# A change to a kernel

A Trainium2 kernel in raw Bass. Each change is traced through the code before it is run; then its result is given, and at the end why.

## The inputs

From the reference program:

~~~python
kernel_name = 'mk_cond_resid_d4_seqx_r8_2f5918'
~~~

The reference program's inputs, by name, type and shape:

~~~text
x: float32 [32, 32, 256]
itok_Bx257_0_4111: int32 [32, 257]
itok_B_37_3939: int32 [32]
itok_B_1_198: int32 [32]
itok_B_0_7: int32 [32]
fside_8xS_0: float32 [8, 32]
L0_cond_Wq: float32 [256, 256]
L0_cond_Wk: float32 [128, 256]
L0_cond_Wv: float32 [128, 256]
L0_cond_Wo: float32 [256, 256]
L0_cond_q_norm_scale: float32 [32]
L0_cond_k_norm_scale: float32 [32]
L0_cond_k_blocks: float32 [4112, 4, 16, 32]
L0_cond_v_blocks: float32 [4112, 4, 16, 32]
L1_cond_weights: float32 [200, 32, 32]
L2_cond_weights: float32 [8, 32, 32]
L3_cond_Wg: float32 [256, 1024]
L3_cond_Wu: float32 [256, 1024]
L3_cond_Wd: float32 [1024, 256]
L3_cond_Ag: float32 [8, 256, 16]
L3_cond_Bg: float32 [8, 16, 1024]
L3_cond_Au: float32 [8, 256, 16]
L3_cond_Bu: float32 [8, 16, 1024]
L3_cond_Ad: float32 [8, 1024, 16]
L3_cond_Bd: float32 [8, 16, 256]
~~~

## The kernel

This version passes the check below. Parts that the changes do not touch are left out, as marked.

~~~python
from contextlib import ExitStack
import concourse.bass as bass
import numpy as np
from concourse import mybir
F32 = mybir.dt.float32
F16 = mybir.dt.float16
F32R = mybir.dt.float32r
I32 = mybir.dt.int32
ALU = mybir.AluOpType
ACT = mybir.ActivationFunctionType
AX = mybir.AxisListType
P = 128
B, T, D = 32, 32, 256
H, G, HD = 8, 4, 32
GS = H // G
HALF = HD // 2
BLOCK, WINDOW = 16, 128
NBLK = 257
CACHE_BLOCKS = 16 * NBLK
GB = P // T
NG = B // GB
NPAIR = NG // 2
KD = D // P
SPAN = WINDOW + T
OLD = 9
SLOTS = 11
WIDTH = SLOTS * BLOCK
BT = 8
NT = B // BT
BK = BT * OLD
BP = BT * SLOTS
BACK = WINDOW // BLOCK
WS = 3
NW = B * WS
KV = 2 * G * HD
KH = G * HD
BELEMS = G * BLOCK * HD
NEW_ROWS = B * T
TILE_ROWS = BK * BLOCK
TILE_AT = np.array([0, TILE_ROWS + B * T])
FF = 1024
NF = FF // P
NR = 128
RANK = 16
SCALE = 256.0 ** -0.5
EPS = 1e-6
THETA = 10000.0
BIG = 2.0 ** 100
TWO_PI = 2.0 * np.pi
PI_PARTS = (6.28125, 0.0019350051879882812, 3.019915981956753e-07)
MAGIC = 1.5 * 2.0 ** 23
PAIR_TOK = 2 * P
def layout(fields):
    at, where = 0, {}
    for name, n in fields:
        where[name] = (at, at + n)
        at += n
    return where, at
# ... lines 59 to 62 left out
C32, C32_N = layout([("tile", NT), ("eighth", BT), ("spread_writer", NW), ("four", NG), ("eye32", B),
                     ("spread_four", P), ("group", GB * NG), ("own", WIDTH)])
def tables():
    p = np.arange(P)
    a = np.zeros((P, C128_N), np.float32)
    def put(arr, where, name, v):
        lo, hi = where[name]
        arr[:, lo:hi] = v
# ... lines 71 to 80 left out
    half = np.arange(HALF, dtype=np.float32) / np.float32(HALF)
# ... lines 82 to 96 left out
    g = np.arange(GB * NG)[None, :]
    put(c, C32, "group", s == (g % NG) * GB + g // NG)
    j, o = np.arange(WIDTH)[None, :] // BLOCK, np.arange(WIDTH)[None, :] % BLOCK
    put(c, C32, "own", (np.minimum(j, OLD - 1) * BT + s % BT) * BLOCK + o + TILE_AT[s // BT % 2])
    return a, b, c
FFN_PIECES = (["lora", "adapt"] + [f"{k}{f}" for f in range(NF) for k in ("gate", "up")]
              + ["down00", "down01", "down10", "down11", "down_lora0", "down_lora1", "tail0", "tail1", "tail2"])
STAGES = ["kt", "exp0", "exp1", "norm0", "norm1", "scores", "den", "pt0", "pt1", "pv", "wo", "mix", "xt", "xf"]
LOOP_ORDER = (
# ... lines 106 to 111 left out
START_PE = [("kt", 0), ("scores", 0), ("first", 0), ("kt", 1), ("prod", 0), ("pt0", 0), ("scores", 1), ("pt1", 0),
            ("pv", 0), ("wo", 0), ("pt0", 1), ("mix", 0), ("pt1", 1), ("xt", 0), ("pv", 1), ("wo", 1), ("mix", 1), ("xt", 1)]
START_ACT = [("kt", 0), ("exp0", 0), ("exp1", 0), ("prod", 0), ("pt0", 0), ("high", "a"), ("exp0", 1), ("pv", 0), ("exp1", 1),
             ("pt0", 1), ("mix", 0), ("high", "g0"), ("xf", 0), ("pv", 1), ("high", "b0"), ("mix", 1), ("xf", 1),
             ("high", "u0"), ("high", "b1")]
START_DVE = [("mask", 0), ("mask", 1), ("kt", 0), ("scores", 0), ("first", 0), ("norm0", 0), ("kt", 1), ("norm1", 0),
             ("scores", 1), ("pt1", 0), ("low", "a"), ("norm0", 1), ("wo", 0), ("norm1", 1), ("pt1", 1),
             ("xf", 0), ("low", "g0"), ("wo", 1), ("low", "b0"), ("xf", 1), ("low", "u0")]
START_POOL = [("gather", 0), ("gather", 1), ("load", 2)]
FIRST_ORDER = (
    [("use", "a"), "lora", "adapt", ("mask", 0), ("low", "b1"), ("use", "g0"), "gate0", ("kt", 0), ("use", "u0"),
     ("use", "b1"), "up0",
     ("scores", 0), ("mask", 1), "gate1", ("first", 1), "up1", ("den", 0), ("prod", 1), "gate2", "up2",
     ("pt0", 0), ("pt1", 0), ("split", "g1"), "gate3", ("pv", 0), ("split", "u1"), "up3", ("wo", 0), ("use", "g1"), "gate4",
     ("mix", 0),
     ("gather", 0), ("load", 3), ("use", "u1"), "up4", ("split", "d0"), "gate5", "up5", ("kt", 1), ("split", "d1"),
# ... lines 128 to 131 left out
def pair_is_first(order):
    return order in (START_PE, START_ACT, START_DVE)
SPLITS = ("a", "g0", "b0", "u0", "b1", "g1", "u1", "d0", "d1", "ad", "bd")
SUMS = 6
KHALF = NG // 2
VK_BANKS = (1, 2, 3, 4)
Q_BANKS = (5, 6, 1, 2)
QT_BANKS = (3, 4, 5, 6)
MIX_BANKS = ((1, 1), (0, 2))
SMALL = {"slots": (0, 0, NT), "writer": (0, 4, 8), "later": (0, 8, 24), "pos": (7, 0, NG), "lens": (7, 32, 64), "subj": (6, 64, 96),
         "scale": (6, 96, 224), "rows": (0, 224, 224 + WIDTH), "place": (0, 400, 400 + B + NG), "bias": (0, 440, 448),
         "qscale": (0, 448, 512)}
def build(nc, x, table, lens, cond, subj, side, Wq, Wk, Wv, Wo, qs, ks, kb, vb, w1, w2,
          Wg, Wu, Wd, Ag, Bg, Au, Bu, Ad, Bd, c128, c96, c32, out):
    ctx = ExitStack()
    with ctx:
        def sb(name, shape, dt=F32):
            return ctx.enter_context(nc.sbuf_tensor(name, shape, dt))
        def share(*layers):
            sizes, made = [], []
            for layer in layers:
                with ExitStack() as inner:
                    made.append([inner.enter_context(nc.sbuf_tensor(name, shape, dt)) for name, shape, dt in layer])
                sizes.append(sum(-(-int(np.prod(shape[1:])) * (2 if dt == F16 else 4) // 32) * 8
                                 for _, shape, dt in layer))
            sb(f"place_of_{layers[0][0][0]}", [P, max(sizes)])
            return made
        def sem(name):
            return ctx.enter_context(nc.semaphore(name))
        table_rows = nc.dram_tensor("table_rows", (2 * TILE_ROWS + NEW_ROWS, KV), F32, kind="Internal").ap()
        mix_rows = nc.dram_tensor("mix_rows", (2, B, T * T), F32, kind="Internal").ap()
        k128 = sb("k128", [P, C128_N])
        k96 = sb("k96", [NW, C96_N])
        k32 = sb("k32", [B, C32_N])
        ones = sb("ones", [P, P])
        primer = sb("primer", [P, 3])
        def c1(name):
            return k128[:, C128[name][0]:C128[name][1]]
        def c9(name):
            return k96[:, C96[name][0]:C96[name][1]]
        def c3(name):
            return k32[:, C32[name][0]:C32[name][1]]
        ident = c1("ident")
# ... lines 175 to 196 left out
        lower, upper = slice(0, FF // 2), slice(FF // 2, FF)
        def thirds(t, c, k=slice(None)):
            return tuple(x[:, k, c] if k != slice(None) else x[:, c] for x in t)
        gu, bb, dd = (gu_raw, gu_high, gu_low), (b_raw, b_high, b_low), (d_raw, d_high, d_low)
        gate_k, up_k, half_d = slice(0, KD), slice(KD, 2 * KD), NF * D // 2
        WEIGHTS = {"a": thirds((a_raw, a_high, a_low), slice(0, 2 * KD * NR)),
# ... lines 203 to 214 left out
        len_i = sb("len_i", [B, 2], I32)
        len_f = sb("len_f", [B, 2])
        bits = sb("bits", [B, 12], I32)
        cond_i = sb("cond_i", [B, 1], I32)
        subj_i = sb("subj_i", [B, 1], I32)
        subj_f = sb("subj_f", [B, 1])
        blk = sb("blk", [B, SLOTS])
        own_blk = sb("own_blk", [B, SLOTS, BT])
        wblk = sb("wblk", [B, B, WS])
        four_len = sb("four_len", [B, NG])
        diag_len = sb("diag_len", [B, B])
# ... lines 226 to 248 left out
        blk_i = sb("blk_i", [BP, NT], I32)
        wblk_f = sb("wblk_f", [NW, 1])
        k_raw = early[:, 0:BELEMS]
        v_raw = early[:, BELEMS:2 * BELEMS]
# ... lines 253 to 262 left out
        moved_by = sb("moved_by", [B, WIDTH])
# ... lines 264 to 270 left out
        R = range(2)
# ... lines 272 to 276 left out
        mask = (sb("mask0", [P, GB, SPAN]), mask1)
# ... lines 278 to 281 left out
        def twin(n):
            return int(n == 1)
        top = [sb(f"top{r}", [P, GB * 2]) for r in R]
        ntop = [sb(f"ntop{r}", [P, GB * 2]) for r in R]
        den = [sb(f"den{r}", [P, GB * 2]) for r in R]
# ... lines 287 to 310 left out
        psum = ctx.enter_context(nc.psum_tensor("bank", [P, 8, 512], F32))
        bank = [psum[:, n, :] for n in range(8)]
        lens_in = sem("lens_in")
        k32_in = sem("k32_in")
# ... lines 315 to 329 left out
        slot_ready = sem("slot_ready")
        slot_psum = sem("slot_psum")
        pos_ready = sem("pos_ready")
        tab_in = sem("tab_in")
        blk_ready = sem("blk_ready")
        k_in = sem("k_in")
        v_in = sem("v_in")
        k_out = [sem(f"k_out{t}") for t in range(NT)]
        v_out = [sem(f"v_out{t}") for t in range(NT)]
        new_out = sem("new_out")
        xt_psum = sem("xt_psum")
        xt_ready = sem("xt_ready")
# ... lines 342 to 378 left out
        kv_in = [sem(f"kv_in{r}") for r in R]
# ... lines 380 to 426 left out
        def xf_half(t, r):
            return t[:, :].rearrange("p (k t) -> p k t", k=KD)[:, :, r * P:(r + 1) * P]
        def over(ap, axis, n):
            ap = ap.unsqueeze(axis)
            shape = list(ap.shape)
            shape[axis] = n
            return ap.broadcast_to(shape)
        LOW_BANKS, HIGH_BANKS = bank[0:4], bank[4:8]
        def turned(r, b):
            return b[1 + 2 * r][:, 0:2 * P]
        def heads(b):
            lo = 0 if b is LOW_BANKS else 4
            return psum[:, lo:lo + 4, 0:2 * T].rearrange("p s (h t) -> p s h t", h=GS)
        def small(name, rows=P):
            at = SMALL[name]
            return psum[0:rows, at[0], at[1]:at[2]]
        blk_rows = psum[0:NW, 7, 0:NT * BP]
        wblk_rows = psum[0:NW, 7, NT * BP:NT * BP + NW]
        later_writes = small("later", NW)
        FFN_BANKS = bank[4:8]
        SCORE = slice(0, 2 * SPAN)
        block = ctx.enter_context(nc.Block())
        @block.sync
        def _(sp):
            sp.dma_start(len_i[:, 0:1], lens.rearrange("(b o) -> b o", o=1)).then_inc(lens_in, 16)
            sp.dma_start(k96[:, :], c96).then_inc(k96_in, 16)
            sp.dma_start(k128[:, 0:C128["hide"][0]], c128[:, 0:C128["hide"][0]]).then_inc(k128_in, 16)
# ... lines 454 to 456 left out
            sp.dma_start(wq_raw[:, :, :], Wq.rearrange("(a p) d -> p a d", p=P)).then_inc(wq_in, 16)
            sp.dma_start(k128[:, C128["hide"][0]:], c128[:, C128["hide"][0]:]).then_inc(masks_in, 16)
            def scatter_rows(t):
                for raw, come, out_sem, at in ((k_raw, k_in, k_out, 0), (v_raw, v_in, v_out, KH)):
                    sp.wait_ge(come, 16 * (t + 1))
                    for g in range(G):
                        lo = int(TILE_AT[t % 2])
                        sp.dma_start(table_rows[lo:lo + TILE_ROWS, at + g * HD:at + (g + 1) * HD].rearrange(
                            "(p o) d -> p o d", o=BLOCK),
                            raw[:, g * BLOCK * HD:(g + 1) * BLOCK * HD].rearrange("p (o d) -> p o d", d=HD)
                        ).then_inc(out_sem[t], 16)
            def new_rows(half):
                sp.wait_ge(v_ready, 2 * half + 2)
                sp.wait_ge(k_ready, half + 1)
                lo = TILE_ROWS + half * NEW_ROWS // 2
                sp.dma_start(table_rows[lo:lo + NEW_ROWS // 2, :].rearrange("(g p) c -> p g c", p=P),
                             new_kv[:, 4 * half:4 * half + 4, :]).then_inc(new_out, 16)
            def mix_blocks():
                sp.wait_ge(mix_out, 32)
                for n, block in enumerate((first_bd, second_bd)):
                    for s in range(GB):
                        sp.dma_start(block[s * T:(s + 1) * T, :, s * T:(s + 1) * T],
                                     mix_rows[n, :, :].rearrange("(g s) (c d) -> s c g d", s=GB, d=T)[s]
                                     ).then_inc(mix_back, 16)
            def gate_up(name, src, a, c):
                sp.dma_start(gu_raw[:, a * KD:(a + 1) * KD, c], src.rearrange("(k p) f -> p k f", p=P)[:, :, c]
                             ).then_inc(w_in[name], 16)
# ... lines 484 to 494 left out
            for a, src in enumerate((Ag, Au)):
                for k in range(KD):
                    at = (a * KD + k) * NR
                    sp.dma_start(a_raw[:, at:at + NR].rearrange("p (n r) -> p n r", r=RANK),
                                 src[:, k * P:(k + 1) * P, :].rearrange("n p r -> p n r")).then_inc(w_in["a"], 16)
            gate_up("g0", Wg, 0, lower)
            sp.wait_ge(zero_set, 2)
            mix_blocks()
            for a, src in enumerate((Bg, Bu)):
                sp.dma_start(b_raw[:, a * FF:(a + 1) * FF], src.rearrange("n r f -> (n r) f")).then_inc(w_in[f"b{a}"], 16)
                if a == 0:
                    gate_up("u0", Wu, 1, lower)
            scatter_rows(1)
            gate_up("g1", Wg, 0, upper)
            gate_up("u1", Wu, 1, upper)
            def next_rows(t):
                for r in R:
                    sp.wait_ge(kv_in[r], 16 * (GB + 1) * 2)
                scatter_rows(t)
            next_rows(2)
            sp.wait_ge(mixer_psum, 2)
            for half in range(2):
                sp.dma_start(d_raw[:, half * half_d:(half + 1) * half_d].rearrange("p (k d) -> p k d", k=NF // 2),
                             Wd[half * FF // 2:(half + 1) * FF // 2, :].rearrange("(k p) f -> p k f", p=P)
                             ).then_inc(w_in[f"d{half}"], 16)
            sp.wait_ge(ssum_ready, SUMS)
            for k in range(NF):
                sp.dma_start(ad_raw[:, k * NR:(k + 1) * NR].rearrange("p (n r) -> p n r", r=RANK),
                             Ad[:, k * P:(k + 1) * P, :].rearrange("n p r -> p n r")).then_inc(w_in["ad"], 16)
            sp.dma_start(bd_raw[:, :], Bd.rearrange("n r f -> (n r) f")).then_inc(w_in["bd"], 16)
            next_rows(3)
            def store(m):
                for r in R:
                    sp.wait_ge(y_ready, 2 * m + r + 1)
                    n = 2 * m + r
                    sp.dma_start(out[GB * n:GB * n + GB, :, :].rearrange("s t d -> (s t) d"),
                                 xs[:, n, :]).then_inc(y_out, 16)
# ... lines 532 to 534 left out
        LOADS = {name: {"a": 2 * KD, "ad": NF}.get(name, 1) for name in SPLITS}
        @block.gpsimd
        def _(pool):
            pool.memset(ones[:, :], 1.0).then_inc(ones_set, 1)
            pool.memset(first_bd[:, :, :], 0.0).then_inc(zero_set, 1)
            pool.memset(second_bd[:, :, :], 0.0).then_inc(zero_set, 1)
            def load_blocks(t):
                for dst, src, seen, done in ((k_raw, kb, k_out, k_in), (v_raw, vb, v_out, v_in)):
                    if t:
                        pool.wait_ge(seen[t - 1], 16 * G)
                    pool.indirect_dma_start(dst, None, src.rearrange("n g o d -> n (g o d)"),
                                            bass.IndirectOffsetOnAxis(ap=blk_i[0:BK, t:t + 1], axis=0)).then_inc(done, 16)
            pool.wait_ge(blk_ready, 1)
            load_blocks(0)
            pool.wait_ge(cond_in, 16)
            pool.wait_ge(subj_in, 16)
            for n, (w, i) in enumerate(((w1, cond_i), (w2, subj_i))):
                pool.indirect_dma_start(mix_raw[:, n, :], None, w.rearrange("n c d -> n (c d)"),
                                        bass.IndirectOffsetOnAxis(ap=i[:, :], axis=0)).then_inc(mix_in, 16)
            pool.indirect_dma_start(side_b[:, :], None, side,
                                    bass.IndirectOffsetOnAxis(ap=subj_i[:, :], axis=0)).then_inc(side_in, 16)
            def prepare(n, r):
                t = n // 2
                pool.wait_ge(place_ready, 1)
                pool.wait_ge(k_out[t], 16 * G)
                pool.wait_ge(v_out[t], 16 * G)
                pool.wait_ge(new_out, 32)
                if t:
                    pool.wait_ge(o_psum, n - 1)
                seen = table_rows if t % 2 else table_rows[0:TILE_ROWS + NEW_ROWS, :]
                for s in range(GB):
                    pool.indirect_dma_start(far[r][:, s, :], None, seen,
                                            bass.IndirectOffsetOnAxis(ap=far_i[:, GB * n + s:GB * n + s + 1], axis=0)
                                            ).then_inc(kv_in[r], 16)
                pool.indirect_dma_start(near[r][:, :], None, seen,
                                        bass.IndirectOffsetOnAxis(ap=near_i[:, n:n + 1], axis=0)
                                        ).then_inc(kv_in[r], 16)
            def normalise(n, r):
                for half in range(2):
                    pool.wait_ge(rden_ready, 2 * n + half + 1)
                    s = slice(2 * half, 2 * half + 2)
                    v = prob[twin(n)][:, s, :, 0:P].rearrange("p s c i -> p (s c) i")
                    scale = rden[r][:, 4 * half:4 * half + 4]
                    pool.tensor_tensor(v, v, over(scale, 2, P), ALU.mult).then_inc(prob_ready, 1)
                    pool.tensor_tensor(prob_near[twin(n)][:, :, s, :].rearrange("p c s i -> p s c i"),
                                       prob[twin(n)][:, s, :, P:SPAN],
                                       over(scale.rearrange("p (s c) -> p s c", c=2), 3, T),
                                       ALU.mult).then_inc(prob_ready, 1)
            for r in R:
                prepare(r, r)
            for r in R:
                pool.wait_ge(kv_in[r], 16 * (GB + 1))
            load_blocks(1)
            def pair_steps(order, m):
                for step in order:
                    if step[0] == "load":
                        load_blocks(step[1])
                    elif step[0] == "gather":
                        if m + 2 < NPAIR:
                            prepare(2 * m + 4 + step[1], step[1])
                    elif step[0] == "den":
                        normalise(2 * m + 2 + step[1], step[1])
# ... lines 597 to 601 left out
        def _(act):
            act.dma_start(tab_i[:, :], table).then_inc(tab_in, 16)
            act.dma_start(k32[:, :], c32).then_inc(k32_in, 16)
            act.dma_start(xs[:, 0:4, :], x[0:16, :, :].rearrange("(g s) t d -> (s t) g d", s=GB)).then_inc(x_in[0], 16)
            for n, s in enumerate((ks, qs)):
                act.dma_start(scale_in_row[:, n, :], s.rearrange("(o d) -> o d", o=1)).then_inc(scale_in, 16)
            act.dma_start(subj_i[:, :], subj.rearrange("(b o) -> b o", o=1)).then_inc(subj_in, 16)
            act.dma_start(cond_i[:, :], cond.rearrange("(b o) -> b o", o=1)).then_inc(cond_in, 16)
            def take_xt(half, k):
                act.wait_ge(xt_psum, 2 * half + k + 1)
                act.copy(x_t[:, k, 4 * half:4 * half + 4, :].rearrange("p g t -> p (g t)"),
                         bank[1 + 2 * half + k][:, :]).then_inc(xt_ready, 1)
            act.wait_ge(ones_set, 1)
            act.activation(primer[:, 0:1], ones[:, 0:1], ACT.Sin)
            act.wait_ge(w_psum, 1)
            act.copy(w_vkq[:, :, 0:KV], bank[5][:, :].rearrange("p (k c) -> p k c", k=KD)).then_inc(w_ready, 1)
            for half in range(2):
                for k in range(KD):
# ... lines 620 to 623 left out
            def take_vk(i):
                act.wait_ge(vk_psum, i + 1)
                src = bank[VK_BANKS[i]][:, :].rearrange("p (t c) -> p t c", t=2)
                n = 2 * i % KHALF
                act.activation(sq[i // 2][:, n * KH:(n + 2) * KH].rearrange("p (t c) -> p t c", c=KH), src[:, :, KH:KV],
                               ACT.Square).then_inc(sq_ready, 1)
                act.copy(new_kv[:, 2 * i:2 * i + 2, KH:KV], src[:, :, 0:KH]).then_inc(v_ready, 1)
            def square_q(i):
                act.wait_ge(q_psum, i + 1)
                act.wait_ge(ssum_ready, i + 1)
                act.activation(sq[i % 2][:, :], bank[Q_BANKS[i]][:, :], ACT.Square).then_inc(sq_ready, 1)
            def root(at, lo, hi):
                act.wait_ge(meansq_ready, at)
                act.activation(rms[:, lo:hi], meansq[:, lo:hi], ACT.Sqrt).then_inc(rms_ready, 1)
            def take_qt(i):
                act.wait_ge(qt_psum, i + 1)
                src = bank[QT_BANKS[i]][:, :].rearrange("p (n s c) -> p (n s) c", n=2, s=GB)
                for c in range(2):
                    last = act.mul(q_bd[:, 2 * i:2 * i + 2, :, c, :, :].rearrange("p n s h t -> p (n s) (h t)"), src,
                                   c1("pair")[:, c:c + 1])
                last.then_inc(qt_ready, 1)
# ... lines 645 to 695 left out
            def take_high(name):
                act.wait_ge(w_in[name], 16 * LOADS[name])
                act.copy(WEIGHTS[name][1], WEIGHTS[name][0]).then_inc(high_ready, 1)
            def h_high_part(m, f):
                act.wait_ge(hf_ready, NF * m + f + 1)
                act.copy(h_high[:, f, :], hf[f % 2][:, :]).then_inc(hhigh_ready, 1)
# ... lines 702 to 738 left out
        def _(dve):
            count = [0]
            def then(ins):
                count[0] += 1
                ins.then_inc(vector_order, 1)
                dve.wait_ge(vector_order, count[0])
            dve.memset(tab_f[:, 0:BACK], 0.0)
            dve.memset(tab_f[:, BACK + NBLK:], 0.0)
            dve.wait_ge(lens_in, 16)
            for k in range(12):
                dve.tensor_scalar(bits[:, k:k + 1], len_i[:, 0:1], k, 1, ALU.logical_shift_right, ALU.bitwise_and)
            then(dve.tensor_scalar(len_i[:, 1:2], len_i[:, 0:1], BLOCK - 1, None, ALU.bitwise_and))
            then(dve.tensor_copy(len_f[:, 0:2], len_i[:, 0:2]))
            dve.wait_ge(k32_in, 16)
            dve.tensor_scalar(four_len[:, :], c3("four"), len_f[:, 0:1], None, ALU.mult)
            dve.tensor_scalar(diag_len[:, :], c3("eye32"), len_f[:, 0:1], None, ALU.mult).then_inc(pos_ready, 1)
            dve.wait_ge(tab_in, 16)
            then(dve.tensor_copy(tab_f[:, BACK:BACK + NBLK], tab_i[:, :]))
            width = SLOTS + 255
            for k in range(7, -1, -1):
                width -= 1 << k
                then(dve.copy_predicated(tab_f[:, 0:width], over(bits[:, 4 + k], 1, width),
                                         tab_f[:, 1 << k:width + (1 << k)]))
            then(dve.tensor_copy(blk[:, :], tab_f[:, 0:SLOTS]))
            dve.tensor_tensor(own_blk[:, :, :], over(blk[:, :], 2, BT), over(c3("eighth"), 1, SLOTS), ALU.mult)
            dve.tensor_tensor(wblk[:, :, :], over(blk[:, BACK:SLOTS], 1, B), over(c3("eye32"), 2, WS), ALU.mult
                              ).then_inc(slot_ready, 1)
            dve.wait_ge(slot_psum, 1)
            dve.tensor_copy(blk_i[:, :], small("slots", BP)).then_inc(blk_ready, 1)
            then(dve.tensor_copy(wblk_f[:, :], small("writer", NW)[:, 0:1]))
            dve.wait_ge(k96_in, 16)
            then(dve.tensor_tensor(wr_off[:, :], c9("wslot"), small("writer", NW)[:, 3:4], ALU.subtract))
            then(dve.tensor_scalar(wr_d[:, :], c9("off"), wr_off[:, 0:1], None, ALU.add))
# ... lines 772 to 775 left out
            dve.scalar_tensor_tensor(later_same[:, :], wblk_rows, wblk_f[:, 0:1], c9("later"), ALU.is_equal, ALU.mult
                                     ).then_inc(later_ready, 1)
            dve.wait_ge(k128_in, 16)
            dve.tensor_scalar(thresh[:, :], small("lens"), -BIG, BIG * WINDOW, ALU.mult, ALU.add)
            then(dve.scalar_tensor_tensor(angle[:, :, :], over(small("pos"), 2, HALF), c1("tok"),
                                          over(c1("freq"), 1, NG), ALU.add, ALU.mult))
# ... lines 782 to 790 left out
            then(dve.scalar_tensor_tensor(r2[:, 1, :], r2[:, 0, :], -1.0, r2[:, 0, :], ALU.mult, ALU.max))
            dve.tensor_scalar(r2[:, 1, :], r2[:, 1, :], -float(np.pi / 2), None, ALU.add).then_inc(arg_ready, 1)
            dve.tensor_tensor(blk_diag[:, :, :], over(blk[:, :], 2, B), over(c3("eye32"), 1, SLOTS), ALU.mult
                              ).then_inc(bdiag_ready, 1)
# ... lines 795 to 802 left out
            then(dve.tensor_copy(subj_f[:, :], subj_i[:, :]))
            dve.tensor_scalar(diag_subj[:, :], c3("eye32"), subj_f[:, 0:1], None, ALU.mult).then_inc(scale_ready, 1)
            dve.wait_ge(brow_psum, 1)
            dve.tensor_scalar(same[:, :, :, :].rearrange("w j t b -> w (j t b)"), blk_rows, wblk_f[:, 0:1], None,
                              ALU.is_equal).then_inc(same_ready, 1)
            def rope_table(n):
                for a, (dst, t) in enumerate(((rope_c, 1), (rope_s, 0))):
                    scale = small("scale")[:, a * 2 * HD:(a + 1) * 2 * HD].rearrange("p (n d) -> p n d", n=2)[:, n, :]
                    last = dve.tensor_tensor(dst[:, n, :, :].rearrange("p g (a f) -> p g a f", a=2),
                                             over(trig[:, t, :, :], 2, 2),
                                             over(scale.rearrange("p (a f) -> p a f", a=2), 1, NG), ALU.mult)
                then(last)
            dve.wait_ge(scale_psum, 1)
            dve.wait_ge(sin_ready, 1)
            dve.tensor_scalar(adapt[:, :], small("subj"), c1("adapter"), None, ALU.is_equal)
            rope_table(0)
            def products(dst_s, dst_c, src, n, groups, nh):
                for a in range(2):
                    mine, other = slice(a * HALF, (a + 1) * HALF), slice((1 - a) * HALF, (2 - a) * HALF)
                    dve.tensor_tensor(dst_s[:, :, :, mine], src[:, :, :, other], over(rope_s[:, n, groups, mine], 2, nh),
                                      ALU.mult)
                return dve.tensor_tensor(dst_c, src, over(rope_c[:, n, groups, :], 2, nh), ALU.mult)
            def by_head(ap, nh):
                return ap.rearrange("p t (h d) -> p t h d", h=nh)
            def k_products(i):
                dve.wait_ge(v_ready, i + 1)
                n = slice(2 * i % KHALF, 2 * i % KHALF + 2)
                products(by_head(k_sin[i // 2][:, n, :], G), by_head(k_cos[i // 2][:, n, :], G),
                         by_head(bank[VK_BANKS[i]][:, :].rearrange("p (t c) -> p t c", t=2)[:, :, KH:KV], G), 0,
                         slice(2 * i, 2 * i + 2), G).then_inc(k_used, 1)
            def sum_squares(j, upto, lo):
                dve.wait_ge(sq_ready, upto)
                dve.tensor_reduce(ssum[:, lo:lo + 16], sq[j % 2][:, :].rearrange("p (a d) -> p a d", d=HD), AX.X, ALU.add
                                  ).then_inc(ssum_ready, 1)
            def mean_squares(upto, lo, hi):
                dve.wait_ge(ssum_ready, upto)
                dve.tensor_scalar(meansq[:, lo:hi], ssum[:, lo:hi], 1.0 / HD, EPS, ALU.mult, ALU.add
                                  ).then_inc(meansq_ready, 1)
            def k_finish(j):
                lo, hi = 16 * j, 16 * (j + 1)
                sum_squares(j, 2 * j + 2, lo)
                mean_squares(j + 1, lo, hi)
                dve.wait_ge(k_used, 2 * j + 2)
                k3 = k_sin[j][:, :, :].rearrange("p t c -> p (t c)")
                then(dve.tensor_tensor(k3, k3, k_cos[j][:, :, :].rearrange("p t c -> p (t c)"), ALU.add))
                dve.wait_ge(rms_ready, j + 1)
                then(dve.reciprocal(rstd[:, lo:hi], rms[:, lo:hi]))
                dve.tensor_tensor(by_head(new_kv[:, 4 * j:4 * j + 4, 0:KH], G), by_head(k_sin[j][:, :, :], G),
                                  over(rstd[:, lo:hi].rearrange("p (t h) -> p t h", h=G), 3, HD), ALU.mult
                                  ).then_inc(k_ready, 1)
            dve.wait_ge(rows_psum, 1)
            won, own = small("rows", B), c3("own")
            then(dve.scalar_tensor_tensor(moved_by[:, :], won, float(TILE_ROWS - 1), own, ALU.add, ALU.subtract))
            then(dve.scalar_tensor_tensor(moved_by[:, :], won, 0.0, moved_by[:, :], ALU.is_gt, ALU.mult))
            then(dve.tensor_tensor(rows[:, :], moved_by[:, :], own, ALU.add))
            width = WIDTH
# ... lines 859 to 871 left out
            dve.wait_ge(place_psum, 1)
            dve.tensor_copy(place_i[:, :], small("place")).then_inc(place_ready, 1)
            dve.wait_ge(mix_in, 32)
            dve.tensor_scalar(mix_raw[:, :, ::T + 1], mix_raw[:, :, ::T + 1], 1.0, None, ALU.add).then_inc(mix_eye, 1)
            def q_sums(i):
                sum_squares(i, 4 + i + 1, NG * G + 16 * i)
            def q_rotate(i):
                dve.wait_ge(q_psum, NPAIR)
                groups = slice(2 * i, 2 * i + 2)
                products(by_head(q_sin[:, groups, :], H), by_head(q_cos[:, groups, :], H),
                         by_head(bank[Q_BANKS[i]][:, :].rearrange("p (t c) -> p t c", t=2), H), 1, groups, H
                         ).then_inc(q_used, 1)
            def q_products(i):
                q_sums(i)
                q_rotate(i)
# ... lines 887 to 904 left out
            dve.wait_ge(masks_in, 16)
            def row(ap, n):
                return ap[:, n, :]
            def make_mask(n):
                if n == 1:
                    dve.wait_ge(qt_psum, NPAIR)
                for s in range(GB):
                    last = dve.scalar_tensor_tensor(mask[twin(n)][:, s, :], c1("posbig"), thresh[:, GB * n + s:GB * n + s + 1],
                                                    c1("hide"), ALU.subtract, ALU.min)
                last.then_inc(mask_ready, 1)
# ... lines 915 to 969 left out
            def h_low_part(m, f):
                dve.wait_ge(hhigh_ready, NF * m + f + 1)
                dve.tensor_tensor(h_low[:, f, :], hf[f % 2][:, :], h_high[:, f, :].bitcast(F32), ALU.subtract
                                  ).then_inc(h_ready, 1)
            def h_whole(m, f):
                b = FFN_BANKS[f % 3]
                at = NF * m + f + 1
                dve.wait_ge(tanh_ready, at)
                dve.scalar_tensor_tensor(gs[f % 2][:, :], th[f % 3][:, :], 1.0, b[:, 0:PAIR_TOK], ALU.add,
                                         ALU.mult).then_inc(gs_ready, 1)
                dve.wait_ge(gs_ready, at)
                dve.scalar_tensor_tensor(hf[f % 2][:, :], b[:, PAIR_TOK:], 0.5, gs[f % 2][:, :], ALU.mult,
                                         ALU.mult).then_inc(hf_ready, 1)
# ... lines 983 to 1033 left out
            def take_low(name):
                dve.wait_ge(high_ready, SPLITS.index(name) + 1)
                raw, high, low = WEIGHTS[name]
                dve.tensor_tensor(low, raw, high.bitcast(F32), ALU.subtract).then_inc(split_ready, 1)
            steps(START_DVE, -1, 0)
            steps(FIRST_ORDER, 0, 1)
# ... lines 1040 to 1044 left out
        def _(pe):
            pe.wait_ge(k32_in, 16)
            pe.wait_ge(ones_set, 1)
            pe.wait_ge(pos_ready, 1)
            pe.matmul(small("writer", NW)[:, 2:4], c3("spread_writer"), len_f[:, 0:2], start=True, stop=True)
            pe.matmul(small("pos"), c3("spread_four"), four_len[:, :], start=True, stop=True)
            pe.matmul(small("lens"), ones[0:B, :], diag_len[:, :], start=True, stop=True)
            pe.wait_ge(slot_ready, 1)
            pe.matmul(small("slots", BP), own_blk[:, :, :].rearrange("s j b -> s (j b)"), c3("tile"), start=True, stop=True)
            pe.matmul(small("writer", NW)[:, 0:2], wblk[:, :, :].rearrange("s w n -> s (w n)"), ones[0:B, 0:2],
                      start=True, stop=True)
            pe.matmul(wblk_rows, ones[0:B, 0:NW], wblk[:, :, :].rearrange("s w n -> s (w n)"), start=True, stop=True
                      ).then_inc(slot_psum, 1)
            pe.wait_ge(later_ready, 1)
            pe.matmul(later_writes, later_same[:, :], writes[:, :], start=True, stop=True).then_inc(later_psum, 1)
            pe.wait_ge(k128_in, 16)
            pe.wait_ge(wvk_in, 32)
# ... lines 1062 to 1073 left out
            pe.matmul(blk_rows, ones[0:B, 0:NW], blk_diag[:, :, :].rearrange("s j m -> s (j m)"), start=True, stop=True
                      ).then_inc(brow_psum, 1)
            def project(i, dst, cols, done):
                for t in range(2):
                    for k in range(KD):
                        last = pe.matmul(bank[dst][:, t * D:(t + 1) * D], x_t[:, k, 2 * i + t, :], w_vkq[:, k, cols],
                                         start=(k == 0), stop=(k == KD - 1))
                last.then_inc(done, 1)
            def project_vk(i):
                pe.wait_ge(xt_ready, 2 + 2 * (i // 2))
                project(i, VK_BANKS[i], slice(0, KV), vk_psum)
            def project_q(i):
                if i >= 2:
                    pe.wait_ge(k_used, i - 1)
                project(i, Q_BANKS[i], slice(KV, 512), q_psum)
            def turn_q(i):
                if i == 0:
                    pe.wait_ge(k_used, 4)
                pe.wait_ge(q_used, i + 1)
                for n in range(2):
                    for h in range(GS):
                        dst = bank[QT_BANKS[i]][:, n * GS * P:(n + 1) * GS * P].rearrange(
                            "p (s h t) -> p h s t", s=GB, h=GS)[:, h, :, :]
                        for k, part in enumerate((q_cos, q_sin)):
                            last = pe.matmul(dst, part[:, 2 * i + n, h * KH:(h + 1) * KH], ident, start=(k == 0),
                                             stop=(k == 1))
                last.then_inc(qt_psum, 1)
# ... lines 1101 to 1103 left out
            pe.matmul(small("scale"), ones[0:1, :], scale_row[:, :, :, :].rearrange("p a n d -> p (a n d)"),
                      start=True, stop=True)
            pe.matmul(small("subj"), ones[0:B, :], diag_subj[:, :], start=True, stop=True).then_inc(scale_psum, 1)
            pe.wait_ge(alive_ready, 1)
            pe.wait_ge(same_ready, 1)
# ... lines 1109 to 1159 left out
            def turn_first(half):
                if half == 0:
                    pe.wait_ge(mix_back, 2 * GB * 16)
                    pe.wait_ge(top_ready, 2)
                else:
                    pe.wait_ge(top_ready, 6)
                for g in range(4):
                    last = pe.transpose(bank[MIX_BANKS[half][0]][:, g * P:(g + 1) * P], first_bd[:, 4 * half + g, :], ident)
                last.then_inc(firstt_psum, 1)
            def compose(half):
                pe.wait_ge(firstt_ready, half + 1)
                for g in range(4):
                    last = pe.matmul(bank[MIX_BANKS[half][1]][:, g * P:(g + 1) * P], first_t[:, 4 * half + g, :],
                                     second_bd[:, 4 * half + g, :], start=True, stop=True)
                last.then_inc(mixer_psum, 1)
# ... lines 1175 to 1268 left out
            def product(dst, w, x, start, stop):
                for n, (a, b) in enumerate(((0, 0), (0, 1), (1, 0))):
                    last = pe.matmul(dst, w[a], x[b], start=start and n == 0, stop=stop and n == 2)
                return last
            def base_product(a, f):
                for k in range(KD):
                    product(FFN_BANKS[f % 3][:, a * PAIR_TOK:(a + 1) * PAIR_TOK],
                            [w[:, a, k, f * P:(f + 1) * P] for w in w_gu], [x[:, k, :] for x in m_xf], k == 0, False)
# ... lines 1277 to 1330 left out
            def down(r, k):
                product(FFN_BANKS[3 - r][:, 0:D], [x[:, k, r * P:(r + 1) * P] for x in m_h],
                        [w[:, k, :] for w in w_d], k == 0, False)
# ... lines 1334 to 1353 left out
NAMES = [("x", "x"), ("itok_Bx257_0_4111", "table"), ("itok_B_37_3939", "lens"), ("itok_B_1_198", "cond"),
# ... lines 1355 to 1359 left out
def kernel(**inputs):
# ... lines 1361 to 1364 left out
    def give(name, a):
        a = np.ascontiguousarray(a)
        arrays[f"in_{name}"] = a
        args[name] = nc.dram_tensor(f"in_{name}", a.shape, mybir.dt.from_np(a.dtype), kind="ExternalInput").ap()
# ... lines 1369 to 1372 left out
    args["out"] = nc.dram_tensor("out", (B, T, D), F32, kind="ExternalOutput").ap()
# ... lines 1374 to 1377 left out
~~~

## The check

Each version is built for the chip and then run in the instruction-level simulator with its race detector on. The run must end, and the outputs must be finite and agree with the reference within bounds. A version can fail by a data race, a semaphore race, a deadlock, NaN or inf, wrong values, a read of memory that it has not written, or a refusal by the build. The simulator fills memory that was never written with NaN and refuses most reads of bytes that still belong to an earlier tile.

## Change 1, to the kernel above

~~~diff
--- before.py
+++ after.py
@@ -28,7 +28,8 @@
 BT = 8
 NT = B // BT
 BK = BT * OLD
-BP = BT * SLOTS
+HB = GB * OLD
+BP = 2 * HB
 BACK = WINDOW // BLOCK
 WS = 3
 NW = B * WS
@@ -36,8 +37,8 @@
 KH = G * HD
 BELEMS = G * BLOCK * HD
 NEW_ROWS = B * T
-TILE_ROWS = BK * BLOCK
-TILE_AT = np.array([0, TILE_ROWS + B * T])
+HALF_ROWS = HB * BLOCK
+HALF_AT = np.array([0, HALF_ROWS + NEW_ROWS])
 FF = 1024
 NF = FF // P
 NR = 128
@@ -97,7 +98,7 @@
     g = np.arange(GB * NG)[None, :]
     put(c, C32, "group", s == (g % NG) * GB + g // NG)
     j, o = np.arange(WIDTH)[None, :] // BLOCK, np.arange(WIDTH)[None, :] % BLOCK
-    put(c, C32, "own", (np.minimum(j, OLD - 1) * BT + s % BT) * BLOCK + o + TILE_AT[s // BT % 2])
+    put(c, C32, "own", (np.minimum(j, OLD - 1) * GB + s % GB) * BLOCK + o + HALF_AT[s // GB % 2])
     return a, b, c
 FFN_PIECES = (["lora", "adapt"] + [f"{k}{f}" for f in range(NF) for k in ("gate", "up")]
               + ["down00", "down01", "down10", "down11", "down_lora0", "down_lora1", "tail0", "tail1", "tail2"])
@@ -121,7 +122,7 @@
 FIRST_ORDER = (
     [("use", "a"), "lora", "adapt", ("mask", 0), ("low", "b1"), ("use", "g0"), "gate0", ("kt", 0), ("use", "u0"),
      ("use", "b1"), "up0",
-     ("scores", 0), ("mask", 1), "gate1", ("first", 1), "up1", ("den", 0), ("prod", 1), "gate2", "up2",
+     ("scores", 0), ("mask", 1), "gate1", ("first", 1), ("den", 0), "up1", ("prod", 1), "gate2", "up2",
      ("pt0", 0), ("pt1", 0), ("split", "g1"), "gate3", ("pv", 0), ("split", "u1"), "up3", ("wo", 0), ("use", "g1"), "gate4",
      ("mix", 0),
      ("gather", 0), ("load", 3), ("use", "u1"), "up4", ("split", "d0"), "gate5", "up5", ("kt", 1), ("split", "d1"),
@@ -138,7 +139,7 @@
 Q_BANKS = (5, 6, 1, 2)
 QT_BANKS = (3, 4, 5, 6)
 MIX_BANKS = ((1, 1), (0, 2))
-SMALL = {"slots": (0, 0, NT), "writer": (0, 4, 8), "later": (0, 8, 24), "pos": (7, 0, NG), "lens": (7, 32, 64), "subj": (6, 64, 96),
+SMALL = {"slots": (0, 0, NT), "writer": (6, 4, 8), "later": (0, 8, 24), "pos": (7, 0, NG), "lens": (7, 32, 64), "subj": (6, 64, 96),
          "scale": (6, 96, 224), "rows": (0, 224, 224 + WIDTH), "place": (0, 400, 400 + B + NG), "bias": (0, 440, 448),
          "qscale": (0, 448, 512)}
 def build(nc, x, table, lens, cond, subj, side, Wq, Wk, Wv, Wo, qs, ks, kb, vb, w1, w2,
@@ -158,7 +159,7 @@
             return made
         def sem(name):
             return ctx.enter_context(nc.semaphore(name))
-        table_rows = nc.dram_tensor("table_rows", (2 * TILE_ROWS + NEW_ROWS, KV), F32, kind="Internal").ap()
+        table_rows = nc.dram_tensor("table_rows", (2 * HALF_ROWS + NEW_ROWS, KV), F32, kind="Internal").ap()
         mix_rows = nc.dram_tensor("mix_rows", (2, B, T * T), F32, kind="Internal").ap()
         k128 = sb("k128", [P, C128_N])
         k96 = sb("k96", [NW, C96_N])
@@ -219,7 +220,7 @@
         subj_i = sb("subj_i", [B, 1], I32)
         subj_f = sb("subj_f", [B, 1])
         blk = sb("blk", [B, SLOTS])
-        own_blk = sb("own_blk", [B, SLOTS, BT])
+        own_blk = sb("own_blk", [B, 2, OLD, GB])
         wblk = sb("wblk", [B, B, WS])
         four_len = sb("four_len", [B, NG])
         diag_len = sb("diag_len", [B, B])
@@ -440,8 +441,8 @@
         def small(name, rows=P):
             at = SMALL[name]
             return psum[0:rows, at[0], at[1]:at[2]]
-        blk_rows = psum[0:NW, 7, 0:NT * BP]
-        wblk_rows = psum[0:NW, 7, NT * BP:NT * BP + NW]
+        blk_rows = psum[0:NW, 7, 0:SLOTS * B]
+        wblk_rows = psum[0:NW, 7, SLOTS * B:SLOTS * B + NW]
         later_writes = small("later", NW)
         FFN_BANKS = bank[4:8]
         SCORE = slice(0, 2 * SPAN)
@@ -457,18 +458,24 @@
             sp.dma_start(wq_raw[:, :, :], Wq.rearrange("(a p) d -> p a d", p=P)).then_inc(wq_in, 16)
             sp.dma_start(k128[:, C128["hide"][0]:], c128[:, C128["hide"][0]:]).then_inc(masks_in, 16)
             def scatter_rows(t):
-                for raw, come, out_sem, at in ((k_raw, k_in, k_out, 0), (v_raw, v_in, v_out, KH)):
-                    sp.wait_ge(come, 16 * (t + 1))
-                    for g in range(G):
-                        lo = int(TILE_AT[t % 2])
-                        sp.dma_start(table_rows[lo:lo + TILE_ROWS, at + g * HD:at + (g + 1) * HD].rearrange(
-                            "(p o) d -> p o d", o=BLOCK),
-                            raw[:, g * BLOCK * HD:(g + 1) * BLOCK * HD].rearrange("p (o d) -> p o d", d=HD)
-                        ).then_inc(out_sem[t], 16)
+                for half in range(2):
+                    lo = int(HALF_AT[half])
+                    own = slice(half * HB, (half + 1) * HB)
+                    for raw, come, out_sem, at in ((k_raw, k_in, k_out, 0), (v_raw, v_in, v_out, KH)):
+                        sp.wait_ge(come, 16 * (t + 1))
+                        for g in range(G):
+                            sp.dma_start(table_rows[lo:lo + HALF_ROWS, at + g * HD:at + (g + 1) * HD].rearrange(
+                                "(p o) d -> p o d", o=BLOCK),
+                                raw[own, g * BLOCK * HD:(g + 1) * BLOCK * HD].rearrange("p (o d) -> p o d", d=HD)
+                            ).then_inc(out_sem[t], 16)
+            def next_rows(t):
+                for r in R:
+                    sp.wait_ge(kv_in[r], 16 * (GB + 1) * t)
+                scatter_rows(t)
             def new_rows(half):
                 sp.wait_ge(v_ready, 2 * half + 2)
                 sp.wait_ge(k_ready, half + 1)
-                lo = TILE_ROWS + half * NEW_ROWS // 2
+                lo = HALF_ROWS + half * NEW_ROWS // 2
                 sp.dma_start(table_rows[lo:lo + NEW_ROWS // 2, :].rearrange("(g p) c -> p g c", p=P),
                              new_kv[:, 4 * half:4 * half + 4, :]).then_inc(new_out, 16)
             def mix_blocks():
@@ -504,19 +511,15 @@
                 sp.dma_start(b_raw[:, a * FF:(a + 1) * FF], src.rearrange("n r f -> (n r) f")).then_inc(w_in[f"b{a}"], 16)
                 if a == 0:
                     gate_up("u0", Wu, 1, lower)
-            scatter_rows(1)
+            next_rows(1)
             gate_up("g1", Wg, 0, upper)
             gate_up("u1", Wu, 1, upper)
-            def next_rows(t):
-                for r in R:
-                    sp.wait_ge(kv_in[r], 16 * (GB + 1) * 2)
-                scatter_rows(t)
-            next_rows(2)
             sp.wait_ge(mixer_psum, 2)
             for half in range(2):
                 sp.dma_start(d_raw[:, half * half_d:(half + 1) * half_d].rearrange("p (k d) -> p k d", k=NF // 2),
                              Wd[half * FF // 2:(half + 1) * FF // 2, :].rearrange("(k p) f -> p k f", p=P)
                              ).then_inc(w_in[f"d{half}"], 16)
+            next_rows(2)
             sp.wait_ge(ssum_ready, SUMS)
             for k in range(NF):
                 sp.dma_start(ad_raw[:, k * NR:(k + 1) * NR].rearrange("p (n r) -> p n r", r=RANK),
@@ -541,9 +544,9 @@
             def load_blocks(t):
                 for dst, src, seen, done in ((k_raw, kb, k_out, k_in), (v_raw, vb, v_out, v_in)):
                     if t:
-                        pool.wait_ge(seen[t - 1], 16 * G)
+                        pool.wait_ge(seen[t - 1], 16 * G * 2)
                     pool.indirect_dma_start(dst, None, src.rearrange("n g o d -> n (g o d)"),
-                                            bass.IndirectOffsetOnAxis(ap=blk_i[0:BK, t:t + 1], axis=0)).then_inc(done, 16)
+                                            bass.IndirectOffsetOnAxis(ap=blk_i[:, t:t + 1], axis=0)).then_inc(done, 16)
             pool.wait_ge(blk_ready, 1)
             load_blocks(0)
             pool.wait_ge(cond_in, 16)
@@ -556,12 +559,12 @@
             def prepare(n, r):
                 t = n // 2
                 pool.wait_ge(place_ready, 1)
-                pool.wait_ge(k_out[t], 16 * G)
-                pool.wait_ge(v_out[t], 16 * G)
+                pool.wait_ge(k_out[t], 16 * G * (r + 1))
+                pool.wait_ge(v_out[t], 16 * G * (r + 1))
                 pool.wait_ge(new_out, 32)
                 if t:
                     pool.wait_ge(o_psum, n - 1)
-                seen = table_rows if t % 2 else table_rows[0:TILE_ROWS + NEW_ROWS, :]
+                seen = table_rows if r else table_rows[0:HALF_ROWS + NEW_ROWS, :]
                 for s in range(GB):
                     pool.indirect_dma_start(far[r][:, s, :], None, seen,
                                             bass.IndirectOffsetOnAxis(ap=far_i[:, GB * n + s:GB * n + s + 1], axis=0)
@@ -745,13 +748,8 @@
             dve.memset(tab_f[:, 0:BACK], 0.0)
             dve.memset(tab_f[:, BACK + NBLK:], 0.0)
             dve.wait_ge(lens_in, 16)
-            for k in range(12):
+            for k in range(11, 3, -1):
                 dve.tensor_scalar(bits[:, k:k + 1], len_i[:, 0:1], k, 1, ALU.logical_shift_right, ALU.bitwise_and)
-            then(dve.tensor_scalar(len_i[:, 1:2], len_i[:, 0:1], BLOCK - 1, None, ALU.bitwise_and))
-            then(dve.tensor_copy(len_f[:, 0:2], len_i[:, 0:2]))
-            dve.wait_ge(k32_in, 16)
-            dve.tensor_scalar(four_len[:, :], c3("four"), len_f[:, 0:1], None, ALU.mult)
-            dve.tensor_scalar(diag_len[:, :], c3("eye32"), len_f[:, 0:1], None, ALU.mult).then_inc(pos_ready, 1)
             dve.wait_ge(tab_in, 16)
             then(dve.tensor_copy(tab_f[:, BACK:BACK + NBLK], tab_i[:, :]))
             width = SLOTS + 255
@@ -760,11 +758,21 @@
                 then(dve.copy_predicated(tab_f[:, 0:width], over(bits[:, 4 + k], 1, width),
                                          tab_f[:, 1 << k:width + (1 << k)]))
             then(dve.tensor_copy(blk[:, :], tab_f[:, 0:SLOTS]))
-            dve.tensor_tensor(own_blk[:, :, :], over(blk[:, :], 2, BT), over(c3("eighth"), 1, SLOTS), ALU.mult)
-            dve.tensor_tensor(wblk[:, :, :], over(blk[:, BACK:SLOTS], 1, B), over(c3("eye32"), 2, WS), ALU.mult
+            dve.wait_ge(k32_in, 16)
+            dve.tensor_tensor(own_blk[:, :, :, :], over(over(blk[:, 0:OLD], 1, 2), 3, GB),
+                              over(c3("eighth").rearrange("s (h b) -> s h b", h=2), 2, OLD), ALU.mult
                               ).then_inc(slot_ready, 1)
+            dve.tensor_tensor(wblk[:, :, :], over(blk[:, BACK:SLOTS], 1, B), over(c3("eye32"), 2, WS), ALU.mult)
+            dve.tensor_scalar(len_i[:, 1:2], len_i[:, 0:1], BLOCK - 1, None, ALU.bitwise_and)
+            for k in range(3):
+                dve.tensor_scalar(bits[:, k:k + 1], len_i[:, 0:1], k, 1, ALU.logical_shift_right, ALU.bitwise_and)
+            then(dve.tensor_scalar(bits[:, 3:4], len_i[:, 0:1], 3, 1, ALU.logical_shift_right, ALU.bitwise_and))
             dve.wait_ge(slot_psum, 1)
             dve.tensor_copy(blk_i[:, :], small("slots", BP)).then_inc(blk_ready, 1)
+            then(dve.tensor_copy(len_f[:, 0:2], len_i[:, 0:2]))
+            dve.tensor_scalar(four_len[:, :], c3("four"), len_f[:, 0:1], None, ALU.mult)
+            dve.tensor_scalar(diag_len[:, :], c3("eye32"), len_f[:, 0:1], None, ALU.mult).then_inc(pos_ready, 1)
+            dve.wait_ge(slot_psum, 2)
             then(dve.tensor_copy(wblk_f[:, :], small("writer", NW)[:, 0:1]))
             dve.wait_ge(k96_in, 16)
             then(dve.tensor_tensor(wr_off[:, :], c9("wslot"), small("writer", NW)[:, 3:4], ALU.subtract))
@@ -852,7 +860,7 @@
                                   ).then_inc(k_ready, 1)
             dve.wait_ge(rows_psum, 1)
             won, own = small("rows", B), c3("own")
-            then(dve.scalar_tensor_tensor(moved_by[:, :], won, float(TILE_ROWS - 1), own, ALU.add, ALU.subtract))
+            then(dve.scalar_tensor_tensor(moved_by[:, :], won, float(HALF_ROWS - 1), own, ALU.add, ALU.subtract))
             then(dve.scalar_tensor_tensor(moved_by[:, :], won, 0.0, moved_by[:, :], ALU.is_gt, ALU.mult))
             then(dve.tensor_tensor(rows[:, :], moved_by[:, :], own, ALU.add))
             width = WIDTH
@@ -1045,14 +1053,15 @@
         def _(pe):
             pe.wait_ge(k32_in, 16)
             pe.wait_ge(ones_set, 1)
+            pe.wait_ge(slot_ready, 1)
+            pe.matmul(small("slots", BP), own_blk[:, :, :, :].rearrange("s h j b -> s (h j b)"), c3("tile"), start=True,
+                      stop=True).then_inc(slot_psum, 1)
             pe.wait_ge(pos_ready, 1)
+            pe.matmul(small("writer", NW)[:, 0:2], wblk[:, :, :].rearrange("s w n -> s (w n)"), ones[0:B, 0:2],
+                      start=True, stop=True)
             pe.matmul(small("writer", NW)[:, 2:4], c3("spread_writer"), len_f[:, 0:2], start=True, stop=True)
             pe.matmul(small("pos"), c3("spread_four"), four_len[:, :], start=True, stop=True)
             pe.matmul(small("lens"), ones[0:B, :], diag_len[:, :], start=True, stop=True)
-            pe.wait_ge(slot_ready, 1)
-            pe.matmul(small("slots", BP), own_blk[:, :, :].rearrange("s j b -> s (j b)"), c3("tile"), start=True, stop=True)
-            pe.matmul(small("writer", NW)[:, 0:2], wblk[:, :, :].rearrange("s w n -> s (w n)"), ones[0:B, 0:2],
-                      start=True, stop=True)
             pe.matmul(wblk_rows, ones[0:B, 0:NW], wblk[:, :, :].rearrange("s w n -> s (w n)"), start=True, stop=True
                       ).then_inc(slot_psum, 1)
             pe.wait_ge(later_ready, 1)
~~~

### Trace

1. Hunks in order.
 - Constants: `HB = GB * OLD` = 4·9 = 36, `BP = 2 * HB` = 72 (was 88), `HALF_ROWS` = 576, `HALF_AT` = [0, 1600].
 - `own` table: row numbers by half.
 - `FIRST_ORDER`: `("den", 0)` one place earlier.
 - `SMALL["writer"]`: PSUM bank 0 to bank 6.
 - `table_rows`: 2·576 + 1024 = 2176 rows.
 - `own_blk`: shape [32, 2, 9, 4].
 - `blk_rows`, `wblk_rows`: written with `SLOTS * B`.
 - `scatter_rows`: two halves, semaphores `k_out[t]`, `v_out[t]`.
 - `next_rows`: waits 80·t, now also for tile 1, and moved for tile 2.
 - `load_blocks`: waits 128, and indexes with `blk_i[:, t:t+1]`.
 - `prepare`: waits `16 * G * (r + 1)`, `seen` chosen by `r`.
 - DVE start: reordered, with `slot_psum` 1 and then 2.
 - Row move constant: `HALF_ROWS - 1`.
 - PE start: slots matmul first.

2. Do rows and partitions agree? `own_blk` flattens as (h j b), so partition p = 36h + 4j + b. The table has `np.minimum(j, OLD - 1) * GB + s % GB` plus `HALF_AT[s // GB % 2]`. For s = 5, j = 2: half 1, block 9, row 1600 + 144 + o. The scatter puts partitions 36..71 at rows 1600..2175, and partition 45 is block 9 of that half. The last row is 1600 + 35·16 + 15 = 2175, inside 2176. New rows occupy 576..1599; `new_rows` starts at 576. The slice for r = 0 ends at 1600, and group n has half n % 2 = r. The addressing closes.

3. Are the new operands legal? `over(over(blk[:, 0:OLD], 1, 2), 3, GB)` goes [32,9], [32,2,9], [32,2,9,4]; the other operand goes [32,8], [32,2,4], [32,2,9,4]. Both match the output, and `products` uses the same number of dimensions on this engine. The slots matmul has 72 stationary columns and 4 moving columns. `blk_i` is [72, 4], and the copy from `small("slots", BP)` fills every row that the gather indexes. `SLOTS * B` = 352 equals the old 4·88.

4. DVE and PE start: can it lock? DVE writes `own_blk` and raises `slot_ready`. PE multiplies and raises `slot_psum` to 1; DVE copies `blk_i`, then makes `four_len` and `diag_len` and raises `pos_ready`. PE then issues writer, pos, lens and `wblk_rows`, and raises `slot_psum` to 2, which DVE awaits. No cycle. PE alone increments `slot_psum`, and its matmuls complete in order, so each threshold names one matmul.

5. Are `wblk`, `len_i` and bits 0..3 ready? `wblk` precedes `pos_ready` on DVE, with waits of `then` between. `len_i[:, 1:2]` and bits 0..2 precede `then(... bits[:, 3:4] ...)` in that FIFO queue, and `len_f` is copied after it. Bits 4..11, which `copy_predicated` reads, precede `then(dve.tensor_copy(tab_f...))`. These close.

6. Does the move to bank 6 collide? While DVE copies slots from bank 0, PE waits for `pos_ready`, which DVE raises later. PE then writes banks 6 and 7 only. The printed reads of `writer` by DVE end with `wr_off`, under `then`, before `later_ready`, and PE waits on that before going further. Some writes of bank 6 lie in lines left out; no guess is made on them.

7. `next_rows`: every tile now reuses both halves. For t = 1 the wait is `kv_in[r]` ≥ 80 for both r, which is all five gathers of `prepare(0, 0)` and `prepare(1, 1)`. Could later gathers fill the count? `prepare(2, 0)` first waits on `k_out[1]`, whose DMAs are issued after this wait. The same holds at 160 and 240. The reuse is ordered.

8. SP order: d loads now precede `next_rows(2)`. Does `mixer_psum` ≥ 2 depend on tile 2? `("first", 1)` stands before `("gather", 0)` in `FIRST_ORDER`, and `compose` shows no wait on tile 2. The bodies of the steps are partly left out; nothing printed makes a cycle. `("den", 0)` moves past `up1` for all engines' lists; its waits on `rden_ready` sit in `normalise`, and no inversion is visible.

9. `load_blocks`: `pool.wait_ge(seen[t - 1], 16 * G * 2)`. `scatter_rows` issues 2 halves × 4 groups on `k_out[t]`: 8·16 = 128. The wait is the full total, so overwriting `k_raw` is safe.

10. `prepare`: `pool.wait_ge(k_out[t], 16 * G * (r + 1))`. For r = 1 the threshold is 128, the total. For r = 0 it is 64. Can 64 be reached without half 0 having landed? SP issues, for tile 0, K half 0 (4 DMAs), V half 0 (4), K half 1 (4), V half 1 (4). All eight K DMAs do `.then_inc(out_sem[t], 16)` on the same `k_out[0]`. Between halves SP executes only `sp.wait_ge(come, 16 * (t + 1))`, already satisfied since the first half. So eight DMAs can be in flight on one semaphore with a waiter at 64.

11. Does the queue supply the missing order? The Trainium skill's DMA page says completion is not FIFO per issuing engine, and that two in-flight DMAs sharing one semaphore let a wait pass early because the later one's engine completions fill the count. For 36 partitions the largest divisor not above 16 is 12, so by the same page each such HWDGE transfer posts 16 − 12 = 4 at issue, before any data. Four transfers of half 1 give 16 at once, and their finished engines add more. So 64 = 48 from half 0 + 16 from half 1 is possible with part of half 0 outstanding.

12. Does another wait in `prepare(0, 0)` cover it? `place_ready` comes from DVE index arithmetic; `new_out` ≥ 32 covers the new rows; `v_out[t]` ≥ 64 has the same form. Neither `place_ready` nor `v_out[t]` ≥ 64 implies that K half 0 landed. The gathers then read `table_rows[0:1600]`, where half 0 lies. The same recurs for `prepare(2, 0)`, `prepare(4, 0)`, `prepare(6, 0)`, where `o_psum` also says nothing of the scatter.

13. Was such a partial wait there before? The old scatter made 4 increments per semaphore and waited 64, the whole count; `new_out` 32 and `mix_back` are whole too. The partial threshold is new.

14. Weighing: addressing, PSUM use, start order and reuse of the rows close in the printed lines. The open fault is the threshold 64 on `k_out[t]` and `v_out[t]`, which different increments can meet. It stands on every schedule as an ambiguous wait, at the first `prepare`. The forecast is a semaphore race. The remaining doubt is whether the detector takes one queue's increments as ordered.

Verdict before the run: it fails with a semaphore race (chance of passing: 17 in 100).

### Result

The version failed with a semaphore race.

~~~text
SemaphoreRace: Pool (I-235) waits for semaphore $135 k_out0 >= 64, which can be met by SP (I-61) (incremented it to 16), SP (I-62) (incremented it to 32), SP (I-63) (incremented it to 48), SP (I-64) (incremented it to 64) and also by SP (I-71) (incremented it to 80), SP (I-72) (incremented it to 96), SP (I-73) (incremented it to 112), SP (I-74) (incremented it to 128): on hardware the wait may pass after either.
~~~

## Trying a fix

Step 10 found it: I-61 to I-64 are the four K DMAs of half 0, I-71 to I-74 those of half 1, all on `k_out0`, where I-235 waits for 64. Each half needs its own semaphore, for `v_out` too; the gathers keep their early start.

~~~diff
--- before.py
+++ after.py
@@ -336,6 +336,6 @@
         k_in = sem("k_in")
         v_in = sem("v_in")
-        k_out = [sem(f"k_out{t}") for t in range(NT)]
-        v_out = [sem(f"v_out{t}") for t in range(NT)]
+        k_out = [sem(f"k_out{half}") for half in range(2)]
+        v_out = [sem(f"v_out{half}") for half in range(2)]
         new_out = sem("new_out")
         xt_psum = sem("xt_psum")
@@ -468,5 +468,5 @@
                                 "(p o) d -> p o d", o=BLOCK),
                                 raw[own, g * BLOCK * HD:(g + 1) * BLOCK * HD].rearrange("p (o d) -> p o d", d=HD)
-                            ).then_inc(out_sem[t], 16)
+                            ).then_inc(out_sem[half], 16)
             def next_rows(t):
                 for r in R:
@@ -545,5 +545,6 @@
                 for dst, src, seen, done in ((k_raw, kb, k_out, k_in), (v_raw, vb, v_out, v_in)):
                     if t:
-                        pool.wait_ge(seen[t - 1], 16 * G * 2)
+                        for half in range(2):
+                            pool.wait_ge(seen[half], 16 * G * t)
                     pool.indirect_dma_start(dst, None, src.rearrange("n g o d -> n (g o d)"),
                                             bass.IndirectOffsetOnAxis(ap=blk_i[:, t:t + 1], axis=0)).then_inc(done, 16)
@@ -560,6 +561,7 @@
                 t = n // 2
                 pool.wait_ge(place_ready, 1)
-                pool.wait_ge(k_out[t], 16 * G * (r + 1))
-                pool.wait_ge(v_out[t], 16 * G * (r + 1))
+                for half in range(r + 1):
+                    pool.wait_ge(k_out[half], 16 * G * (t + 1))
+                    pool.wait_ge(v_out[half], 16 * G * (t + 1))
                 pool.wait_ge(new_out, 32)
                 if t:
~~~

Each half adds 64 per tile to its own semaphore, so `16 * G * (t + 1)` is the whole count through tile t. Tile t + 1 adds only after `k_in` or `v_in`, whose load waited for both halves of tile t; the uncounted increments are therefore ordered. Four semaphores fewer are used. The risks are a left-out use of `k_out[t]` and a second fault in the moved start or bank 6, which this race may have hidden. Chance of passing: 79 in 100.

The patched version passed the check.

With one semaphore per half, every wait of `load_blocks` and `prepare` on `k_out` and `v_out` counts all the increments that its semaphore gets up to its tile. The pass shows that no left-out line fails the check with the new index; the patched version was not run on a chip. The patch cures the fault, on `v_out` too, and gives up no overlap: the gathers for r = 0 still start after half 0.

## Why change 1 failed

The deciding rule, from the message and the Trainium skill's DMA page, is that SP's issue order does not order completion, so a partial count on a semaphore shared by transfers in flight does not show which landed. Before the change, four transfers made up the whole count of each semaphore.

A chip would be exposed too (not run): by that page an early pass lets the gathers read `table_rows` before half 0 has landed.

The trace in hindsight. The forecast was right; steps 10 and 11 decided it.

The result settles step 14's doubt: the checker does not treat one queue's increments as ordered.

Step 12's `v_out[t]` ≥ 64 is the same fault, not named by the message.

Steps 6 and 8 left points to lines left out; the patch touches neither the bank 6 move nor the `FIRST_ORDER` change, and the passing run raised nothing there in the simulator.

To carry over. When a change splits a batch of DMAs into parts and lets a reader wait for the first part's share of a common semaphore, check whether the second part's increments are ordered after that wait or after the first part's increments; if they are ordered after neither, the partial count does not identify the first part.
